# Rework of the last block's schedule, pair buffers and load waits in the DLRM tower kernel

A Trainium2 kernel in raw Bass, reviewed for correctness before it was run.

## The reference

~~~python
import numpy as np
import jax
import jax.numpy as jnp
def _softmax(x, axis=-1):
    return jax.nn.softmax(x, axis=axis)
def _gelu(x):
    return jax.nn.gelu(x, approximate=True)
def _silu(x):
    return jax.nn.silu(x)
def _sigmoid(x):
    return jax.nn.sigmoid(x)
def _layernorm(x, axis=-1, eps=1e-05):
    m = jnp.mean(x, axis=axis, keepdims=True)
    v = jnp.var(x, axis=axis, keepdims=True)
    return (x - m) / jnp.sqrt(v + eps)
def _scatter_add(tgt, idx, src, axis=0):
    return tgt.at[idx].add(src)
def _segment_sum(src, seg, n):
    return jax.ops.segment_sum(src, seg, n)
kernel_name = 'mk_dlrm_tower_d1_rec_r8_ea8353'
def setup_inputs(seed: int=0):
    np.random.seed(seed)
    _w = jnp.asarray
    def _rec_inputs():
        import jax
        import jax.numpy as jnp
        _tk = jax.random.key(seed)
        ids = jnp.stack([jax.random.randint(jax.random.fold_in(_tk, 200 + f), (2048,), 0, v, jnp.int32) for f, v in enumerate([1000, 1250, 1250, 1250, 1250, 1000, 1250, 1000, 1250, 125000, 12500, 1000, 1250, 1000, 1000, 1000, 12500, 1250, 1000, 12500, 1250, 12500, 1250, 1000, 12500, 1000])], axis=1)
        tbl_0 = 0.05 * jax.random.normal(jax.random.fold_in(_tk, 500 + 0), (1000, 128), jnp.float32)
        tbl_1 = 0.05 * jax.random.normal(jax.random.fold_in(_tk, 500 + 1), (1250, 128), jnp.float32)
        tbl_2 = 0.05 * jax.random.normal(jax.random.fold_in(_tk, 500 + 2), (1250, 128), jnp.float32)
        tbl_3 = 0.05 * jax.random.normal(jax.random.fold_in(_tk, 500 + 3), (1250, 128), jnp.float32)
        tbl_4 = 0.05 * jax.random.normal(jax.random.fold_in(_tk, 500 + 4), (1250, 128), jnp.float32)
        tbl_5 = 0.05 * jax.random.normal(jax.random.fold_in(_tk, 500 + 5), (1000, 128), jnp.float32)
        tbl_6 = 0.05 * jax.random.normal(jax.random.fold_in(_tk, 500 + 6), (1250, 128), jnp.float32)
        tbl_7 = 0.05 * jax.random.normal(jax.random.fold_in(_tk, 500 + 7), (1000, 128), jnp.float32)
        tbl_8 = 0.05 * jax.random.normal(jax.random.fold_in(_tk, 500 + 8), (1250, 128), jnp.float32)
        tbl_9 = 0.05 * jax.random.normal(jax.random.fold_in(_tk, 500 + 9), (125000, 128), jnp.float32)
        tbl_10 = 0.05 * jax.random.normal(jax.random.fold_in(_tk, 500 + 10), (12500, 128), jnp.float32)
        tbl_11 = 0.05 * jax.random.normal(jax.random.fold_in(_tk, 500 + 11), (1000, 128), jnp.float32)
        tbl_12 = 0.05 * jax.random.normal(jax.random.fold_in(_tk, 500 + 12), (1250, 128), jnp.float32)
        tbl_13 = 0.05 * jax.random.normal(jax.random.fold_in(_tk, 500 + 13), (1000, 128), jnp.float32)
        tbl_14 = 0.05 * jax.random.normal(jax.random.fold_in(_tk, 500 + 14), (1000, 128), jnp.float32)
        tbl_15 = 0.05 * jax.random.normal(jax.random.fold_in(_tk, 500 + 15), (1000, 128), jnp.float32)
        tbl_16 = 0.05 * jax.random.normal(jax.random.fold_in(_tk, 500 + 16), (12500, 128), jnp.float32)
        tbl_17 = 0.05 * jax.random.normal(jax.random.fold_in(_tk, 500 + 17), (1250, 128), jnp.float32)
        tbl_18 = 0.05 * jax.random.normal(jax.random.fold_in(_tk, 500 + 18), (1000, 128), jnp.float32)
        tbl_19 = 0.05 * jax.random.normal(jax.random.fold_in(_tk, 500 + 19), (12500, 128), jnp.float32)
        tbl_20 = 0.05 * jax.random.normal(jax.random.fold_in(_tk, 500 + 20), (1250, 128), jnp.float32)
        tbl_21 = 0.05 * jax.random.normal(jax.random.fold_in(_tk, 500 + 21), (12500, 128), jnp.float32)
        tbl_22 = 0.05 * jax.random.normal(jax.random.fold_in(_tk, 500 + 22), (1250, 128), jnp.float32)
        tbl_23 = 0.05 * jax.random.normal(jax.random.fold_in(_tk, 500 + 23), (1000, 128), jnp.float32)
        tbl_24 = 0.05 * jax.random.normal(jax.random.fold_in(_tk, 500 + 24), (12500, 128), jnp.float32)
        tbl_25 = 0.05 * jax.random.normal(jax.random.fold_in(_tk, 500 + 25), (1000, 128), jnp.float32)
        _rk = jax.random.fold_in(_tk, 7)
        r_bottom_output = -0.000520686 + 1.00062 * jax.random.normal(jax.random.fold_in(_rk, 101), (2048, 128), jnp.float32)
        W_top1 = 0.0456912 * jax.random.normal(jax.random.fold_in(_tk, 801), (479, 512), jnp.float32)
        W_top2 = 0.0441942 * jax.random.normal(jax.random.fold_in(_tk, 802), (512, 256), jnp.float32)
        W_top3 = 0.0625 * jax.random.normal(jax.random.fold_in(_tk, 803), (256, 1), jnp.float32)
        b_top1 = jnp.zeros((512,), jnp.float32)
        b_top2 = jnp.zeros((256,), jnp.float32)
        return (r_bottom_output, ids, tbl_0, tbl_1, tbl_2, tbl_3, tbl_4, tbl_5, tbl_6, tbl_7, tbl_8, tbl_9, tbl_10, tbl_11, tbl_12, tbl_13, tbl_14, tbl_15, tbl_16, tbl_17, tbl_18, tbl_19, tbl_20, tbl_21, tbl_22, tbl_23, tbl_24, tbl_25, W_top1, b_top1, W_top2, b_top2, W_top3)
    r_bottom_output, ids, tbl_0, tbl_1, tbl_2, tbl_3, tbl_4, tbl_5, tbl_6, tbl_7, tbl_8, tbl_9, tbl_10, tbl_11, tbl_12, tbl_13, tbl_14, tbl_15, tbl_16, tbl_17, tbl_18, tbl_19, tbl_20, tbl_21, tbl_22, tbl_23, tbl_24, tbl_25, W_top1, b_top1, W_top2, b_top2, W_top3 = _rec_inputs()
    def _L0_rec_setup():
        import jax, jax.numpy as jnp
        import numpy as np
        NUM_FEATURES = 27
        _TRIU_I, _TRIU_J = np.triu_indices(NUM_FEATURES, k=1)
        key = jax.random.key(seed)
        k1, k2 = jax.random.split(key)
        bottom_output = jax.random.normal(k1, (2048, 128), dtype=jnp.float32)
        embeddings = jax.random.normal(k2, (2048, 26, 128), dtype=jnp.float32)
        return {'bottom_output': bottom_output, 'embeddings': embeddings}
    _L0_rec_all = _L0_rec_setup()
    _L0_rec_in = {k: v for k, v in _L0_rec_all.items() if k in ()}
    del _L0_rec_all
    return {'r_bottom_output': r_bottom_output, 'ids': ids, 'tbl_0': tbl_0, 'tbl_1': tbl_1, 'tbl_2': tbl_2, 'tbl_3': tbl_3, 'tbl_4': tbl_4, 'tbl_5': tbl_5, 'tbl_6': tbl_6, 'tbl_7': tbl_7, 'tbl_8': tbl_8, 'tbl_9': tbl_9, 'tbl_10': tbl_10, 'tbl_11': tbl_11, 'tbl_12': tbl_12, 'tbl_13': tbl_13, 'tbl_14': tbl_14, 'tbl_15': tbl_15, 'tbl_16': tbl_16, 'tbl_17': tbl_17, 'tbl_18': tbl_18, 'tbl_19': tbl_19, 'tbl_20': tbl_20, 'tbl_21': tbl_21, 'tbl_22': tbl_22, 'tbl_23': tbl_23, 'tbl_24': tbl_24, 'tbl_25': tbl_25, 'W_top1': W_top1, 'b_top1': b_top1, 'W_top2': W_top2, 'b_top2': b_top2, 'W_top3': W_top3}
def reference(r_bottom_output, ids, tbl_0, tbl_1, tbl_2, tbl_3, tbl_4, tbl_5, tbl_6, tbl_7, tbl_8, tbl_9, tbl_10, tbl_11, tbl_12, tbl_13, tbl_14, tbl_15, tbl_16, tbl_17, tbl_18, tbl_19, tbl_20, tbl_21, tbl_22, tbl_23, tbl_24, tbl_25, W_top1, b_top1, W_top2, b_top2, W_top3):
    import jax
    import jax.numpy as jnp
    def _L0_rec_ref(bottom_output, embeddings):
        import jax, jax.numpy as jnp
        import numpy as np
        NUM_FEATURES = 27
        _TRIU_I, _TRIU_J = np.triu_indices(NUM_FEATURES, k=1)
        all_emb = jnp.concatenate([bottom_output[:, None, :], embeddings], axis=1)
        gram = jnp.einsum('bfd,bgd->bfg', all_emb, all_emb)
        return gram[:, _TRIU_I, _TRIU_J]
    e = jnp.stack([tbl_0[ids[:, 0]], tbl_1[ids[:, 1]], tbl_2[ids[:, 2]], tbl_3[ids[:, 3]], tbl_4[ids[:, 4]], tbl_5[ids[:, 5]], tbl_6[ids[:, 6]], tbl_7[ids[:, 7]], tbl_8[ids[:, 8]], tbl_9[ids[:, 9]], tbl_10[ids[:, 10]], tbl_11[ids[:, 11]], tbl_12[ids[:, 12]], tbl_13[ids[:, 13]], tbl_14[ids[:, 14]], tbl_15[ids[:, 15]], tbl_16[ids[:, 16]], tbl_17[ids[:, 17]], tbl_18[ids[:, 18]], tbl_19[ids[:, 19]], tbl_20[ids[:, 20]], tbl_21[ids[:, 21]], tbl_22[ids[:, 22]], tbl_23[ids[:, 23]], tbl_24[ids[:, 24]], tbl_25[ids[:, 25]]], axis=1)
    z = _L0_rec_ref(r_bottom_output, e)
    z = z.reshape(z.shape[0], -1)
    h = jnp.concatenate([z, r_bottom_output], axis=1)
    h = jnp.maximum(h @ W_top1 + b_top1, 0.0)
    h = jnp.maximum(h @ W_top2 + b_top2, 0.0)
    y = h @ W_top3
    return y
_drawn_inputs = setup_inputs
def setup_inputs(seed=0):
    import zlib
    import numpy as np
    out = dict(_drawn_inputs(seed))
    spreads = {'b_top1': (0.0, 0.1), 'b_top2': (0.0, 0.1)}
    factors = {}
    for name, (base, spread) in spreads.items():
        noise = np.random.default_rng([zlib.crc32(name.encode()), seed]).standard_normal(out[name].shape)
        drawn = base * np.exp(spread * noise) if base else spread * noise
        out[name] = jnp.asarray(drawn.astype(out[name].dtype))
    for name, factor in factors.items():
        out[name] = (out[name] * factor).astype(out[name].dtype)
    return out
~~~

## The kernel before

This version passed the check below.

~~~python
from contextlib import ExitStack
import numpy as np
import concourse.bass as bass
from concourse import mybir
F32 = mybir.dt.float32
F16 = mybir.dt.float16
F32R = mybir.dt.float32r
I32 = mybir.dt.int32
ALU = mybir.AluOpType
ACT = mybir.ActivationFunctionType
P = 128
BATCH = 2048
D = 128
NTAB = 26
NF = NTAB + 1
FP = 32
TILES = BATCH // P
TB = 2
BLOCKS = TILES // TB
NB = TB * P
S = 4
Q = P // S
QB = TB * Q
UQ = 16
UNITS = Q // UQ
K = (NF - 1) // 2
FC = 9
PC = FC * K
NC = NF // FC
GW = NF + K
H1, H2 = 512, 256
V = 1000
VP = 125
VC = V // VP
SPLIT = 2
PICKED = [0, 5, 7, 11, 13, 14, 15]
X = len(PICKED)
TABLE_AT = [f for f in range(NTAB) if f not in PICKED] + PICKED
R = NF - X
ORDER = [0] + [f + 1 for f in TABLE_AT]
def cut(start, sizes, end):
    out = []
    for n in sizes:
        out.append(range(start, start + n))
        start += n
    assert start == end
    return out
ROWS = cut(0, [4, 4, 4, 4, 3, 1], R)
PICKS = cut(R, [2, 2, 2, 1], NF)
NR, NP = len(ROWS), len(PICKS)
HOT = 2
assert NP % HOT == 0
STEPS = [("gram", 1, 0), ("rows", 0, 0), ("gram", 1, 1), ("pick", 0), ("rows", 0, 1), ("pick", 1),
         ("rows", 0, 2), ("pick", 2), ("rows", 0, 3), ("pick", 3), ("rows", 0, 4), ("rows", 0, 5),
         ("dense", 1), ("gram", 0, 0), ("rows", 1, 0), ("gram", 0, 1), ("rows", 1, 1),
         ("rows", 1, 2), ("dense", 2), ("rows", 1, 3), ("rows", 1, 4), ("rows", 1, 5), ("dense", 3)]
LAST_STEPS = STEPS[:STEPS.index(("dense", 1)) + 1] + [
    ("gram", 0, 0), ("bottom", 0), ("rows", 1, 0), ("gram", 0, 1), ("dense", 2), ("rows", 1, 1), ("rows", 1, 2),
    ("dense", 3), ("rows", 1, 3), ("rows", 1, 4), ("dense", 1, 0), ("rows", 1, 5)]
GROUP_AT = {step: n for n, step in enumerate(s for s in STEPS if s[0] in ("pick", "rows"))}
GROUPS = len(GROUP_AT)
RING = 4
assert GROUPS % RING == 0
assert list(GROUP_AT) == [s for s in LAST_STEPS if s[0] in ("pick", "rows")]
FEAT_START = [min(GROUP_AT["rows", t, 0], GROUP_AT["pick", 0]) for t in range(TB)]
FEAT_END = [max(GROUP_AT["rows", t, NR - 1], GROUP_AT["pick", NP - 1]) + 1 for t in range(TB)]
ROWS_END = [GROUP_AT["rows", t, NR - 1] + 1 for t in range(TB)]
MLP = 7
RUNS = BLOCKS + 1
SP_SAMPLES, ACT_SAMPLES, POOL_SAMPLES = (0, 1), (2,), (3,)
def pair_rows():
    rows = []
    for f in range(NF):
        for k in range(1, K + 1):
            a, b = sorted((ORDER[f], ORDER[(f + k) % NF]))
            rows.append(a * NF - a * (a + 1) // 2 + b - a - 1)
    return rows
def wait(eng, sem, value):
    if isinstance(value, int) and value <= 0:
        return
    eng.wait_ge(sem, value)
def tower(nc, bottom, idx_rows, idx_cols, tables, w1p, w1b, b1, w2, b2, w3, consts, out):
    with ExitStack() as ctx:
        def sb(name, shape, dt=F32):
            return ctx.enter_context(nc.sbuf_tensor(name, shape, dt))
        def sem(name):
            return ctx.enter_context(nc.semaphore(name))
        const = sb("const", [P, P + VC])
        ident = const[:, 0:P]
        w1p_sb = sb("w1p_sb", [PC, NC, H1])
        w1b_sb = sb("w1b_sb", [P, H1])
        w2_sb = sb("w2_sb", [P, H1 // P, H2])
        w3_sb = sb("w3_sb", [P, H2 // P])
        b1_sb = sb("b1_sb", [P, H1 // P])
        b2_sb = sb("b2_sb", [P, H2 // P])
        parts = sb("parts", [VP, X, SPLIT, VC, D], F32R)
        raw = [sb(f"raw{n}", [VP, VC, D]) for n in range(2)]
        idx = [sb(f"idx{t}", [P, R - 1], I32) for t in range(TB)]
        rows = [sb(f"rows{t}", [P, R, D]) for t in range(TB)]
        feat = [sb(f"feat{t}", [P, Q, S, FP]) for t in range(TB)]
        ids32 = sb("ids32", [P, X * NB], I32)
        ids16 = sb("ids16", [P, X * NB], F16)
        onehot = [sb(f"onehot{h}", [VP, VC, 2 * NB], F32R) for h in range(HOT)]
        gram = sb("gram", [P, NF, QB])
        gram_last = gram[:, :, :].rearrange("p g q -> p (g q)").rearrange("p (t g q) -> p t g q", t=TB, g=NF)
        pairs = sb("pairs", [PC, NC, S, QB])
        pairs_last = pairs[:, :, :, :].rearrange("p c s q -> p (c s q)")\
            .rearrange("p (t c s q) -> p t c s q", t=TB, c=NC, s=S)
        botT = sb("botT", [P, S, TB, Q])
        h1 = sb("h1", [P, H1 // P, NB])
        h2 = sb("h2", [P, H2 // P, NB])
        y = sb("y", [1, BLOCKS, NB])
        scratch = nc.dram_tensor("scratch", (BLOCKS - 1, P, GW, QB), F32, kind="Internal").ap()
        scratch_last = nc.dram_tensor("scratch_last", (TB, P, GW, Q), F32, kind="Internal").ap()
        turn_ps = ctx.enter_context(nc.psum_tensor("turn_ps", [P, RING, 4, P], F32))
        gram_ps = ctx.enter_context(nc.psum_tensor("gram_ps", [P, 2, 512], F32))
        mlp_ps = ctx.enter_context(nc.psum_tensor("mlp_ps", [P, 2, 2, NB], F32))
        const_in = sem("const_in")
        weights_in = sem("weights_in")
        raw_in = [sem(f"raw_in{n}") for n in range(2)]
        split = sem("split")
        part_lo = sem("part_lo")
        pad_zero = sem("pad_zero")
        idx_in = [sem(f"idx_in{t}") for t in range(TB)]
        bottom_in = [sem(f"bottom_in{t}") for t in range(TB)]
        ids_in = sem("ids_in")
        gathered = [[sem(f"gathered{t}_{k}") for k in range(NR)] for t in range(TB)]
        tile_open = sem("tile_open")
        group_done = sem("group_done")
        group_out = sem("group_out")
        ids_fp16 = sem("ids_fp16")
        onehot_done = sem("onehot_done")
        unit_done = sem("unit_done")
        unit_out = sem("unit_out")
        gram_stored = sem("gram_stored")
        pairs_in = [sem(f"pairs_in{c}") for c in range(NC)]
        last_pairs_in = [sem(f"last_pairs_in{c}") for c in range(NC)]
        last_pairs_pool = [sem(f"last_pairs_pool{c}") for c in range(NC)]
        bot_done = sem("bot_done")
        mlp_done = sem("mlp_done")
        mlp_out = sem("mlp_out")
        y_stored = sem("y_stored")
        block = ctx.enter_context(nc.Block())
        def pair_rows_of(scratch_of, c, s):
            flat = scratch_of[s * FP:(s + 1) * FP, :, :].rearrange("f g q -> (f g) q")
            at = FC * c * (GW + 1) + 1
            return flat[at:at + FC * (GW + 1), :].rearrange("(f g) n -> f g n", g=GW + 1)[:, 0:K, :]
        def load_last_pairs(eng, samples, loaded):
            eng.wait_ge(gram_stored, 2 * 16 * RUNS)
            for c in range(NC):
                for s in samples:
                    eng.dma_start(pairs_last[:, TB - 1, c, s, :], pair_rows_of(scratch_last[TB - 1], c, s))\
                        .then_inc(loaded[c], 16)
        @block.sync
        def _(sp):
            def load_ids(b):
                wait(sp, ids_fp16, b)
                sp.dma_start(ids32[:, :], idx_cols[b].to_broadcast((P, X * NB))).then_inc(ids_in, 16)
            def load_tile(b, t):
                T = TB * b + t
                wait(sp, group_done, GROUPS * (b - 1) + ROWS_END[t])
                sp.dma_start(idx[t][:, :], idx_rows[T]).then_inc(idx_in[t], 16)
                sp.dma_start(rows[t][:, 0, :], bottom[T]).then_inc(bottom_in[t], 16)
            def store_gram(units, gram_of, scratch_of):
                sp.wait_ge(unit_out, units)
                sp.dma_start(scratch_of[:, 0:NF, :], gram_of).then_inc(gram_stored, 16)
                sp.dma_start(scratch_of[:, NF:GW, :], gram_of[:, 0:K, :]).then_inc(gram_stored, 16)
            def load_pairs(run, pairs_of, scratch_of):
                sp.wait_ge(gram_stored, 2 * 16 * (run + 1))
                sp.wait_ge(bot_done, run + 1)
                for c in range(NC):
                    for s in range(S):
                        sp.dma_start(pairs_of(c, s), pair_rows_of(scratch_of, c, s)).then_inc(pairs_in[c], 16)
            def store_block(b):
                store_gram(TB * UNITS * (b + 1), gram[:, :, :], scratch[b])
            def load_block(b):
                load_pairs(b, lambda c, s: pairs[:, c, s, :], scratch[b])
            def store_y(blocks, samples, runs):
                sp.wait_ge(mlp_out, MLP * runs)
                sp.dma_start(out[:, blocks, samples], y[:, blocks, samples]).then_inc(y_stored, 16)
            def load_raw(n):
                wait(sp, part_lo, n - 1)
                sp.dma_start(raw[n % 2][:, :, :], tables[PICKED[n]].rearrange("(c p) d -> p c d", p=VP))\
                    .then_inc(raw_in[n % 2], 16)
            load_tile(0, 0)
            load_ids(0)
            sp.dma_start(const[:, :], consts).then_inc(const_in, 16)
            load_raw(0)
            load_raw(1)
            load_tile(0, 1)
            for n in range(2, X):
                load_raw(n)
            for dst, src in ((w1p_sb, w1p), (w1b_sb, w1b), (w2_sb, w2), (w3_sb, w3), (b1_sb, b1), (b2_sb, b2)):
                sp.dma_start(dst[:], src).then_inc(weights_in, 16)
            load_ids(1)
            load_tile(1, 0)
            with sp.Fori(1, BLOCKS - 1) as i:
                load_tile(i, 1)
                store_block(i - 1)
                load_ids(i + 1)
                load_block(i - 1)
                load_tile(i + 1, 0)
            load_tile(BLOCKS - 1, 1)
            store_block(BLOCKS - 2)
            load_block(BLOCKS - 2)
            for t in range(TB):
                store_gram(TB * UNITS * (BLOCKS - 1) + UNITS * (t + 1), gram_last[:, t, :, :], scratch_last[t])
                if t == 0:
                    load_pairs(BLOCKS - 1, lambda c, s: pairs_last[:, 0, c, s, :], scratch_last[0])
            load_last_pairs(sp, SP_SAMPLES, last_pairs_in)
            store_y(slice(0, BLOCKS - 1), slice(0, NB), BLOCKS - 1)
            store_y(slice(BLOCKS - 1, BLOCKS), slice(0, P), BLOCKS)
            store_y(slice(BLOCKS - 1, BLOCKS), slice(P, NB), RUNS)
            sp.wait_ge(y_stored, 16 * 3)
        @block.gpsimd
        def _(pool):
            def gather_tile(b, t):
                pool.wait_ge(idx_in[t], 16 * (b + 1))
                wait(pool, group_done, GROUPS * (b - 1) + ROWS_END[t])
                pool.sem_inc(tile_open, 1)
                for k, group in enumerate(ROWS):
                    for j in group:
                        if j == 0:
                            continue
                        pool.indirect_dma_start(
                            rows[t][:, j, :], None, tables[TABLE_AT[j - 1]],
                            bass.IndirectOffsetOnAxis(ap=idx[t][:, j - 1:j], axis=0)).then_inc(gathered[t][k], 16)
            for t in range(TB):
                gather_tile(0, t)
            with pool.Fori(1, BLOCKS) as i:
                for t in range(TB):
                    gather_tile(i, t)
            pool.wait_ge(bot_done, BLOCKS)
            load_last_pairs(pool, POOL_SAMPLES, last_pairs_pool)
        @block.tensor
        def _(pe):
            def group_slot(b, n):
                wait(pe, group_out, GROUPS * b + n - RING + 1)
            def turn_rows(b, t, k):
                n = GROUP_AT["rows", t, k]
                group_slot(b, n)
                if k == 0:
                    pe.wait_ge(bottom_in[t], 16 * (b + 1))
                loads = len([j for j in ROWS[k] if j])
                pe.wait_ge(gathered[t][k], 16 * loads * (b + 1))
                for a, j in enumerate(ROWS[k]):
                    last = pe.transpose(turn_ps[:, n % RING, a, :], rows[t][:, j, :], ident)
                last.then_inc(group_done, 1)
            def pick_rows(b, g):
                n = GROUP_AT["pick", g]
                group_slot(b, n)
                pe.wait_ge(onehot_done, NP * b + g + 1)
                for a, j in enumerate(PICKS[g]):
                    x = j - R
                    if isinstance(b, int) and b == 0:
                        pe.wait_ge(part_lo, x + 1)
                    for c in range(VC):
                        for m in range(SPLIT):
                            last = pe.matmul(turn_ps[:, n % RING, 2 * a:2 * a + 2, :], parts[:, x, m, c, :],
                                             onehot[g % HOT][:, c, a * NB:(a + 1) * NB],
                                             start=(c == 0 and m == 0), stop=(c == VC - 1 and m == SPLIT - 1))
                last.then_inc(group_done, 1)
            def gram_unit(b, t, u):
                T = TB * b + t
                if u == 0:
                    pe.wait_ge(group_out, GROUPS * b + FEAT_END[t])
                wait(pe, unit_out, UNITS * T + u - 1)
                for r in range(UQ):
                    for s in range(S):
                        last = pe.matmul(gram_ps[s * FP:(s + 1) * FP, u % 2, r * NF:(r + 1) * NF],
                                         feat[t][:, u * UQ + r, s, :], feat[t][:, u * UQ + r, s, 0:NF],
                                         start=(r == 0), stop=True, skip_group_check=True)
                last.then_inc(unit_done, 1)
            def dense(run, layer, t=None):
                n = NB if t is None else P
                if layer == 1:
                    pe.wait_ge(bot_done, run + 1)
                    if t is not None:
                        pe.wait_ge(mlp_out, MLP * run)
                    if isinstance(run, int) and run == 0:
                        pe.wait_ge(weights_in, 16 * 6)
                    bot = botT[:, :, :, :].rearrange("d s t q -> d (s t q)") if t is None else botT[:, :, t, :]
                    for j in range(4):
                        pe.matmul(mlp_ps[:, j // 2, j % 2, 0:n], w1b_sb[:, j * P:(j + 1) * P], bot,
                                  start=(j % 2 == 0), stop=False, skip_group_check=True)
                    for c in range(NC):
                        if t == TB - 1:
                            pe.wait_ge(last_pairs_in[c], 16 * (S - len(POOL_SAMPLES)))
                            pe.wait_ge(last_pairs_pool[c], 16 * len(POOL_SAMPLES))
                        else:
                            pe.wait_ge(pairs_in[c], 16 * S * (run + 1))
                        chunk = pairs[:, c, :, :] if t is None else pairs_last[:, t, c, :, :]
                        for j in range(4):
                            last = pe.matmul(mlp_ps[:, j // 2, j % 2, 0:n], w1p_sb[:, c, j * P:(j + 1) * P],
                                             chunk.rearrange("p s q -> p (s q)"),
                                             start=False, stop=(c == NC - 1), skip_group_check=True)
                            if c == NC - 1:
                                last.then_inc(mlp_done, 1)
                elif layer == 2:
                    for j in range(2):
                        for c in range(4):
                            if j == 0:
                                pe.wait_ge(mlp_out, MLP * run + max(2, c + 1))
                            last = pe.matmul(mlp_ps[:, j, 0, 0:n], w2_sb[:, c, j * P:(j + 1) * P], h1[:, c, 0:n],
                                             start=(c == 0), stop=(c == 3))
                        last.then_inc(mlp_done, 1)
                else:
                    for c in range(2):
                        pe.wait_ge(mlp_out, MLP * run + 5 + c)
                        last = pe.matmul(mlp_ps[0:1, 0, 0, 0:n], w3_sb[:, c:c + 1], h2[:, c, 0:n],
                                         start=(c == 0), stop=(c == 1))
                    last.then_inc(mlp_done, 1)
            def first_block():
                for kind, *step in STEPS:
                    if kind == "pick":
                        pick_rows(0, *step)
                    elif kind == "rows":
                        turn_rows(0, *step)
                    elif kind == "gram" and step[0] == 0:
                        gram_unit(0, *step)
            def block_steps(b, steps):
                for kind, *step in steps:
                    if kind == "pick":
                        pick_rows(b, *step)
                    elif kind == "rows":
                        turn_rows(b, *step)
                    elif kind == "gram":
                        gram_unit(b - step[0], *step)
                    elif kind == "dense":
                        dense(b - 1 if len(step) == 1 else b, *step)
            pe.wait_ge(const_in, 16)
            pe.wait_ge(pad_zero, TB)
            first_block()
            with pe.Fori(1, BLOCKS - 1) as i:
                block_steps(i, STEPS)
            block_steps(BLOCKS - 1, LAST_STEPS)
            for u in range(UNITS):
                gram_unit(BLOCKS - 1, 1, u)
            for layer in (2, 3):
                dense(BLOCKS - 1, layer, 0)
            for layer in (1, 2, 3):
                dense(RUNS - 1, layer, 1)
        @block.scalar
        def _(act):
            def feat_free(b, n, t):
                if n == FEAT_START[t]:
                    wait(act, unit_done, UNITS * (TB * (b - 1) + t + 1))
                    wait(act, bot_done, b)
            def rows_copy(b, t, k):
                n, group = GROUP_AT["rows", t, k], ROWS[k]
                act.wait_ge(group_done, GROUPS * b + n + 1)
                feat_free(b, n, t)
                act.activation(feat[t][:, :, :, group.start:group.stop].rearrange("d q s f -> d f s q"),
                               turn_ps[:, n % RING, 0:len(group), :].rearrange("d f (s q) -> d f s q", s=S),
                               ACT.Copy).then_inc(group_out, 1)
            def picks_copy(b, g):
                n, group = GROUP_AT["pick", g], PICKS[g]
                bank = turn_ps[:, n % RING, 0:TB * len(group), :].rearrange("d (f t) n -> d t f n", t=TB)
                act.wait_ge(group_done, GROUPS * b + n + 1)
                for t in range(TB):
                    feat_free(b, n, t)
                    last = act.activation(feat[t][:, :, :, group.start:group.stop].rearrange("d q s f -> d f s q"),
                                          bank[:, t, :, :].rearrange("d f (s q) -> d f s q", s=S), ACT.Copy)
                last.then_inc(group_out, 1)
            def copy_group(b, kind, step):
                if kind == "rows":
                    rows_copy(b, *step)
                elif kind == "pick":
                    picks_copy(b, *step)
            def bottom_copy(run, groups, tiles):
                act.wait_ge(group_out, groups)
                for t in tiles:
                    last = act.activation(botT[:, :, t, :], feat[t][:, :, :, 0].rearrange("d q s -> d s q"), ACT.Copy)
                last.then_inc(bot_done, 1)
            def dense_copy(run, layer, t=None):
                n = NB if t is None else P
                for j in {1: range(4), 2: range(4, 6), 3: range(6, 7)}[layer]:
                    act.wait_ge(mlp_done, MLP * run + (j // 2 * 2 + 2 if layer == 1 else j + 1))
                    if layer == 1:
                        last = act.activation(h1[:, j, 0:n], mlp_ps[:, j // 2, j % 2, 0:n], ACT.Relu,
                                              bias=b1_sb[:, j:j + 1])
                    elif layer == 2:
                        last = act.activation(h2[:, j - 4, 0:n], mlp_ps[:, j - 4, 0, 0:n], ACT.Relu,
                                              bias=b2_sb[:, j - 4:j - 3])
                    elif t is None:
                        last = act.activation(y[0:1, run, :].rearrange("p (t s q) -> p s t q", s=S, t=TB),
                                              mlp_ps[0:1, 0, 0, :].rearrange("p (s t q) -> p s t q", s=S, t=TB),
                                              ACT.Copy)
                    else:
                        last = act.activation(y[0:1, BLOCKS - 1, t * P:(t + 1) * P], mlp_ps[0:1, 0, 0, 0:P], ACT.Copy)
                    last.then_inc(mlp_out, 1)
            def first_block():
                for kind, *step in STEPS:
                    copy_group(0, kind, step)
                bottom_copy(0, GROUPS, range(TB))
            def block_steps(b, steps):
                for kind, *step in steps:
                    copy_group(b, kind, step)
                    if kind == "dense":
                        dense_copy(b - 1 if len(step) == 1 else b, *step)
                    elif kind == "bottom":
                        bottom_copy(b, GROUPS * b + FEAT_END[0], step)
            first_block()
            act.wait_ge(weights_in, 16 * 6)
            with act.Fori(1, BLOCKS - 1) as i:
                block_steps(i, STEPS)
                bottom_copy(i, GROUPS * (i + 1), range(TB))
            block_steps(BLOCKS - 1, LAST_STEPS)
            bottom_copy(RUNS - 1, GROUPS * BLOCKS, (1,))
            load_last_pairs(act, ACT_SAMPLES, last_pairs_in)
            for layer in (2, 3):
                dense_copy(BLOCKS - 1, layer, 0)
            for layer in (1, 2, 3):
                dense_copy(RUNS - 1, layer, 1)
        @block.vector
        def _(dve):
            def ids_convert(b):
                dve.wait_ge(ids_in, 16 * (b + 1))
                wait(dve, onehot_done, NP * b)
                dve.tensor_copy(ids16[:, :], ids32[:, :]).then_inc(ids_fp16, 1)
            def onehots(b, g):
                group = PICKS[g]
                if g == 0:
                    dve.wait_ge(ids_fp16, b + 1)
                if g < HOT:
                    wait(dve, group_done, GROUPS * (b - 1) + GROUP_AT["pick", g + NP - HOT] + 1)
                else:
                    dve.wait_ge(group_done, GROUPS * b + GROUP_AT["pick", g - HOT] + 1)
                for c in range(VC):
                    last = dve.tensor_scalar(onehot[g % HOT][:, c, 0:len(group) * NB],
                                             ids16[0:VP, (group.start - R) * NB:(group.stop - R) * NB],
                                             const[0:VP, P + c:P + c + 1], None, ALU.is_equal)
                last.then_inc(onehot_done, 1)
            def gram_copy(T, t, gram_of):
                if t == 0:
                    wait(dve, gram_stored, 16 * T)
                for u in range(UNITS):
                    dve.wait_ge(unit_done, UNITS * T + u + 1)
                    dve.tensor_copy(gram_of[:, :, u * UQ:(u + 1) * UQ].rearrange("p g q -> p q g"),
                                    gram_ps[:, u % 2, 0:UQ * NF].rearrange("p (q g) -> p q g", g=NF))\
                       .then_inc(unit_out, 1)
            for t in range(TB):
                dve.memset(feat[t][:, :, :, NF:FP], 0.0).then_inc(pad_zero, 1)
            dve.wait_ge(const_in, 16)
            def cut_table(n):
                whole = raw[n % 2]
                dve.wait_ge(raw_in[n % 2], 16 * (n // 2 + 1))
                dve.tensor_copy(parts[:, n, 0, :, :], whole[:, :, :]).then_inc(split, 1)
                dve.wait_ge(split, n + 1)
                dve.tensor_tensor(parts[:, n, 1, :, :], whole[:, :, :], parts[:, n, 0, :, :], ALU.subtract)\
                   .then_inc(part_lo, 1)
            ids_convert(0)
            for g in range(NP):
                onehots(0, g)
                for j in PICKS[g]:
                    cut_table(j - R)
            gram_copy(0, 0, gram[:, :, 0:Q])
            with dve.Fori(1, BLOCKS - 1) as i:
                ids_convert(i)
                for g in range(HOT):
                    onehots(i, g)
                gram_copy(2 * i - 1, 1, gram[:, :, Q:QB])
                for g in range(HOT, NP):
                    onehots(i, g)
                gram_copy(2 * i, 0, gram[:, :, 0:Q])
            ids_convert(BLOCKS - 1)
            for g in range(HOT):
                onehots(BLOCKS - 1, g)
            gram_copy(TILES - 3, 1, gram[:, :, Q:QB])
            for g in range(HOT, NP):
                onehots(BLOCKS - 1, g)
            for t in range(TB):
                gram_copy(TILES - TB + t, t, gram_last[:, t, :, :])
def kernel(**inputs):
    import concourse.bacc as bacc
    from concourse.bass_utils import run_bass_kernel_spmd
    nc = bacc.Bacc("TRN2", target_bir_lowering=False, num_devices=1)
    arrays = {}
    def given(name, a):
        a = np.ascontiguousarray(a)
        arrays[name] = a
        return nc.dram_tensor(name, a.shape, mybir.dt.from_np(a.dtype), kind="ExternalInput").ap()
    ids = np.asarray(inputs["ids"])
    w1 = np.asarray(inputs["W_top1"])
    npairs = NF * K
    bottom = given("bottom", np.asarray(inputs["r_bottom_output"]).reshape(TILES, P, D))
    idx_rows = given("idx_rows", ids[:, TABLE_AT[:R - 1]].reshape(TILES, P, R - 1))
    idx_cols = given("idx_cols", ids[:, PICKED].reshape(BLOCKS, NB, X).transpose(0, 2, 1).reshape(BLOCKS, 1, X * NB))
    tables = [given(f"tbl_{f}", inputs[f"tbl_{f}"]) for f in range(NTAB)]
    w1p = given("w1p", w1[pair_rows()].reshape(NC, PC, H1).transpose(1, 0, 2))
    w1b = given("w1b", w1[npairs:])
    b1 = given("b1", np.asarray(inputs["b_top1"]).reshape(H1 // P, P).T)
    w2 = given("w2", np.asarray(inputs["W_top2"]).reshape(H1 // P, P, H2).transpose(1, 0, 2))
    b2 = given("b2", np.asarray(inputs["b_top2"]).reshape(H2 // P, P).T)
    w3 = given("w3", np.asarray(inputs["W_top3"]).reshape(H2 // P, P).T)
    consts = np.zeros((P, P + VC), np.float32)
    consts[:, 0:P] = np.eye(P)
    consts[:, P:] = np.arange(P)[:, None] + VP * np.arange(VC)[None, :]
    consts = given("consts", consts)
    out = nc.dram_tensor("out", (1, BLOCKS, NB), F32, kind="ExternalOutput").ap()
    tower(nc, bottom, idx_rows, idx_cols, tables, w1p, w1b, b1, w2, b2, w3, consts, out)
    r = run_bass_kernel_spmd(nc, [arrays], core_ids=[0])
    return r.results[0]["out"].reshape(BATCH, 1)
~~~

## The change

The change shortens the kernel's tail. In the last block the Tensor engine computes the first tile's Gram units before the dense layers of the previous block, so the first tile's Gram store can start earlier. The last two tiles get SBUF pair buffers of their own instead of views of `pairs`, so their loads no longer wait for `bot_done`. The Activation queue's share of the final pair loads moves to the GpSimd queue.

~~~diff
--- before.py
+++ after.py
@@ -53,11 +53,11 @@
 STEPS = [("gram", 1, 0), ("rows", 0, 0), ("gram", 1, 1), ("pick", 0), ("rows", 0, 1), ("pick", 1),
          ("rows", 0, 2), ("pick", 2), ("rows", 0, 3), ("pick", 3), ("rows", 0, 4), ("rows", 0, 5),
          ("dense", 1), ("gram", 0, 0), ("rows", 1, 0), ("gram", 0, 1), ("rows", 1, 1),
          ("rows", 1, 2), ("dense", 2), ("rows", 1, 3), ("rows", 1, 4), ("rows", 1, 5), ("dense", 3)]
-LAST_STEPS = STEPS[:STEPS.index(("dense", 1)) + 1] + [
-    ("gram", 0, 0), ("bottom", 0), ("rows", 1, 0), ("gram", 0, 1), ("dense", 2), ("rows", 1, 1), ("rows", 1, 2),
-    ("dense", 3), ("rows", 1, 3), ("rows", 1, 4), ("dense", 1, 0), ("rows", 1, 5)]
+LAST_STEPS = STEPS[:STEPS.index(("dense", 1))] + [
+    ("gram", 0, 0), ("rows", 1, 0), ("gram", 0, 1), ("dense", 1), ("bottom", 0), ("rows", 1, 1), ("rows", 1, 2),
+    ("dense", 2), ("rows", 1, 3), ("dense", 3), ("rows", 1, 4), ("dense", 1, 0), ("rows", 1, 5)]
 GROUP_AT = {step: n for n, step in enumerate(s for s in STEPS if s[0] in ("pick", "rows"))}
 GROUPS = len(GROUP_AT)
 RING = 4
 assert GROUPS % RING == 0
@@ -66,9 +66,9 @@
 FEAT_END = [max(GROUP_AT["rows", t, NR - 1], GROUP_AT["pick", NP - 1]) + 1 for t in range(TB)]
 ROWS_END = [GROUP_AT["rows", t, NR - 1] + 1 for t in range(TB)]
 MLP = 7
 RUNS = BLOCKS + 1
-SP_SAMPLES, ACT_SAMPLES, POOL_SAMPLES = (0, 1), (2,), (3,)
+SP_SAMPLES, POOL_SAMPLES = (0, 1), (2, 3)
 def pair_rows():
     rows = []
     for f in range(NF):
         for k in range(1, K + 1):
@@ -103,10 +103,9 @@
         onehot = [sb(f"onehot{h}", [VP, VC, 2 * NB], F32R) for h in range(HOT)]
         gram = sb("gram", [P, NF, QB])
         gram_last = gram[:, :, :].rearrange("p g q -> p (g q)").rearrange("p (t g q) -> p t g q", t=TB, g=NF)
         pairs = sb("pairs", [PC, NC, S, QB])
-        pairs_last = pairs[:, :, :, :].rearrange("p c s q -> p (c s q)")\
-            .rearrange("p (t c s q) -> p t c s q", t=TB, c=NC, s=S)
+        pairs_last = [sb(f"pairs_last{t}", [PC, NC, S, Q]) for t in range(TB)]
         botT = sb("botT", [P, S, TB, Q])
         h1 = sb("h1", [P, H1 // P, NB])
         h2 = sb("h2", [P, H2 // P, NB])
         y = sb("y", [1, BLOCKS, NB])
@@ -148,9 +147,9 @@
         def load_last_pairs(eng, samples, loaded):
             eng.wait_ge(gram_stored, 2 * 16 * RUNS)
             for c in range(NC):
                 for s in samples:
-                    eng.dma_start(pairs_last[:, TB - 1, c, s, :], pair_rows_of(scratch_last[TB - 1], c, s))\
+                    eng.dma_start(pairs_last[TB - 1][:, c, s, :], pair_rows_of(scratch_last[TB - 1], c, s))\
                         .then_inc(loaded[c], 16)
         @block.sync
         def _(sp):
             def load_ids(b):
@@ -166,15 +165,15 @@
                 sp.dma_start(scratch_of[:, 0:NF, :], gram_of).then_inc(gram_stored, 16)
                 sp.dma_start(scratch_of[:, NF:GW, :], gram_of[:, 0:K, :]).then_inc(gram_stored, 16)
             def load_pairs(run, pairs_of, scratch_of):
                 sp.wait_ge(gram_stored, 2 * 16 * (run + 1))
-                sp.wait_ge(bot_done, run + 1)
                 for c in range(NC):
                     for s in range(S):
                         sp.dma_start(pairs_of(c, s), pair_rows_of(scratch_of, c, s)).then_inc(pairs_in[c], 16)
             def store_block(b):
                 store_gram(TB * UNITS * (b + 1), gram[:, :, :], scratch[b])
             def load_block(b):
+                sp.wait_ge(bot_done, b + 1)
                 load_pairs(b, lambda c, s: pairs[:, c, s, :], scratch[b])
             def store_y(blocks, samples, runs):
                 sp.wait_ge(mlp_out, MLP * runs)
                 sp.dma_start(out[:, blocks, samples], y[:, blocks, samples]).then_inc(y_stored, 16)
@@ -205,9 +204,9 @@
             load_block(BLOCKS - 2)
             for t in range(TB):
                 store_gram(TB * UNITS * (BLOCKS - 1) + UNITS * (t + 1), gram_last[:, t, :, :], scratch_last[t])
                 if t == 0:
-                    load_pairs(BLOCKS - 1, lambda c, s: pairs_last[:, 0, c, s, :], scratch_last[0])
+                    load_pairs(BLOCKS - 1, lambda c, s: pairs_last[0][:, c, s, :], scratch_last[0])
             load_last_pairs(sp, SP_SAMPLES, last_pairs_in)
             store_y(slice(0, BLOCKS - 1), slice(0, NB), BLOCKS - 1)
             store_y(slice(BLOCKS - 1, BLOCKS), slice(0, P), BLOCKS)
             store_y(slice(BLOCKS - 1, BLOCKS), slice(P, NB), RUNS)
@@ -229,9 +228,8 @@
                 gather_tile(0, t)
             with pool.Fori(1, BLOCKS) as i:
                 for t in range(TB):
                     gather_tile(i, t)
-            pool.wait_ge(bot_done, BLOCKS)
             load_last_pairs(pool, POOL_SAMPLES, last_pairs_pool)
         @block.tensor
         def _(pe):
             def group_slot(b, n):
@@ -288,9 +286,9 @@
                             pe.wait_ge(last_pairs_in[c], 16 * (S - len(POOL_SAMPLES)))
                             pe.wait_ge(last_pairs_pool[c], 16 * len(POOL_SAMPLES))
                         else:
                             pe.wait_ge(pairs_in[c], 16 * S * (run + 1))
-                        chunk = pairs[:, c, :, :] if t is None else pairs_last[:, t, c, :, :]
+                        chunk = pairs[:, c, :, :] if t is None else pairs_last[t][:, c, :, :]
                         for j in range(4):
                             last = pe.matmul(mlp_ps[:, j // 2, j % 2, 0:n], w1p_sb[:, c, j * P:(j + 1) * P],
                                              chunk.rearrange("p s q -> p (s q)"),
                                              start=False, stop=(c == NC - 1), skip_group_check=True)
@@ -406,9 +404,8 @@
                 block_steps(i, STEPS)
                 bottom_copy(i, GROUPS * (i + 1), range(TB))
             block_steps(BLOCKS - 1, LAST_STEPS)
             bottom_copy(RUNS - 1, GROUPS * BLOCKS, (1,))
-            load_last_pairs(act, ACT_SAMPLES, last_pairs_in)
             for layer in (2, 3):
                 dense_copy(BLOCKS - 1, layer, 0)
             for layer in (1, 2, 3):
                 dense_copy(RUNS - 1, layer, 1)
~~~

## The check

The check is the build for the chip, then a run in the instruction-level simulator with its race detector on. The run must end, and the outputs must be finite and agree with the reference within bounds. The ways it can end:

A. it passes
B. a data race: two accesses to the same memory (SBUF, PSUM or DRAM) that nothing orders, a PSUM bank conflict among them
C. a semaphore race: a wait that different increments can meet, or an increment or clear that is not ordered with a wait and can change what the wait sees
D. deadlock or hang: instructions wait on each other for ever, whether the build finds the cycle, the simulator stops, or the run times out
E. NaN or inf turns up in an output or on the way
F. wrong values: finite, but they differ from the reference by more than the check allows
G. a read of memory that was never written or still holds another tile's data, or an access out of bounds
H. the build refuses the kernel: no space, an operand or instruction that the hardware rules do not allow, or a check of the builder such as low-precision accumulation
I. the chip stops the program with an error

## The review, before the run

**SBUF space.** The old allocations sum to about 200,664 bytes per partition. The largest are `parts` at 57,344, `feat` and `onehot` at 32,768 each, and `rows` at 20,480. The two new `pairs_last` tensors add 2 × 1,536, giving about 203,736. That is below about 208 KiB.

**Group order.** `LAST_STEPS` keeps the pick/rows order, so the assert against `GROUP_AT` holds. Ring waits still resolve: rows(1,4) is n=14 and needs `group_out` 112+11=123, which is the copy of rows(1,0).

**Deadlock.** PE's `dense(6,1)` needs `pairs_in` 448. That needs `load_block(6)`, `bot_done` 7 and `unit_out` 28, all produced earlier. `dense(7,1,0)` needs `pairs_in` 512 and `bot_done` 8, and neither depends on anything later in PE's stream. No cycle was found.

**botT.** ACT runs `dense_copy(6,1)`, which waits for all four `mlp_done` increments, before `("bottom", 0)` overwrites `botT[:, :, 0, :]`. PE has finished reading by then. Safe.

**mlp_ps, h1, h2.** `dense(6,1)` waits for `bot_done` 7, which follows the layer-3 copy of run 5. `dense(7,1,0)` waits for `mlp_out` 49. Safe.

**Final tile loads.** `last_pairs_in[c]` gets two SP loads (32), and PE waits for 16·(4−2)=32. `last_pairs_pool[c]` gets two Pool loads (32), and PE waits for 32. Both queues first wait for `gram_stored` 288, the full total. The destination is private, so dropping Pool's `bot_done` wait is safe.

**gram and scratch_last.** DVE's `gram_copy(14, 0, …)` still waits for `gram_stored` 224. The first last-tile load waits for 256 before the second store is issued. Safe.

**pairs_in: the least trusted place.** `load_pairs` no longer contains `sp.wait_ge(bot_done, run + 1)`. Only `load_block` keeps it. The bytes are now private, but the last `load_pairs(BLOCKS - 1, …)` still does `.then_inc(pairs_in[c], 16)` on the semaphores that `load_block(BLOCKS - 2)` uses.

PE's `dense(6,1)` waits for `pairs_in[c]` ≥ 16·4·7 = 448, while run 7 takes the count on to 512. The wait is sound if no run-7 increment can arrive before it has passed.

Previously two paths ensured that. `bot_done` 8 came after ACT's copies of `dense(6,1)`. PE also ran `("dense", 1)` before `("gram", 0, 0)`, so `unit_out` 30 implied that the wait had passed.

Both paths are gone:
- PE now issues `("gram", 0, 0)` and `("gram", 0, 1)` before `("dense", 1)`.
- DVE copies those units and `unit_out` reaches 30.
- SP stores, waits for `gram_stored` 256, and issues the run-7 loads. None of these waits involves `pairs_in` or `dense(6,1)`.

SP itself never waits for its run-6 pair loads. Issue order on its queue does not help. The Trainium skill's "DMA: Bandwidth & Descriptors" page says that completion is not FIFO per issuing engine, and that two in-flight DMAs sharing a semaphore can satisfy a wait before the earlier one has landed. For example, 384 from runs 0–5, three run-6 loads (48) and one run-7 load (16) make 448 as well.

In practice the store round trip probably lets run 6 finish first, so the values would likely be right. A race detector that works from ordering should still object to the shared semaphore. The rest of the kernel never leaves such a partial wait: `raw_in`, `idx_in` and `gathered` are split, and every reuse is ordered after the preceding wait. The main way to pass is a detector that treats one queue's DMAs as completing in order, or one that judges only the timing that occurred.

**Numerics, shapes.** `pairs_last[t][:, c, :, :]` flattens to [117, 128] as before. Arithmetic and dtypes are unchanged.

A 20%, B 6%, C 67%, D 2%, E 0.5%, F 1.5%, G 1%, H 1.5%, I 0.5%.

Forecast: C

## The result

The version failed with a semaphore race.

~~~text
SemaphoreRace: SP (I-235) increments semaphore 132:pairs_in0 from 448 to 464 and is not ordered after PE (I-1855)'s wait for it >= 448, which can be met by SP (I-219) (incremented it to 400), SP (I-220) (incremented it to 416), SP (I-221) (incremented it to 432), SP (I-222) (incremented it to 448) and also by SP (I-220) (incremented it to 416), SP (I-221) (incremented it to 432), SP (I-222) (incremented it to 448) and this update: on hardware the wait may pass after either.
~~~

## The repair

A later version passed the same check. Against the failing version:

~~~diff
--- before.py
+++ after.py
@@ -133,7 +133,7 @@
         unit_out = sem("unit_out")
         gram_stored = sem("gram_stored")
         pairs_in = [sem(f"pairs_in{c}") for c in range(NC)]
-        last_pairs_in = [sem(f"last_pairs_in{c}") for c in range(NC)]
+        last_pairs_in = [[sem(f"last_pairs_in{t}_{c}") for c in range(NC)] for t in range(TB)]
         last_pairs_pool = [sem(f"last_pairs_pool{c}") for c in range(NC)]
         bot_done = sem("bot_done")
         mlp_done = sem("mlp_done")
@@ -164,16 +164,16 @@
                 sp.wait_ge(unit_out, units)
                 sp.dma_start(scratch_of[:, 0:NF, :], gram_of).then_inc(gram_stored, 16)
                 sp.dma_start(scratch_of[:, NF:GW, :], gram_of[:, 0:K, :]).then_inc(gram_stored, 16)
-            def load_pairs(run, pairs_of, scratch_of):
+            def load_pairs(run, pairs_of, scratch_of, bottoms, loaded):
                 sp.wait_ge(gram_stored, 2 * 16 * (run + 1))
+                wait(sp, bot_done, bottoms)
                 for c in range(NC):
                     for s in range(S):
-                        sp.dma_start(pairs_of(c, s), pair_rows_of(scratch_of, c, s)).then_inc(pairs_in[c], 16)
+                        sp.dma_start(pairs_of(c, s), pair_rows_of(scratch_of, c, s)).then_inc(loaded[c], 16)
             def store_block(b):
                 store_gram(TB * UNITS * (b + 1), gram[:, :, :], scratch[b])
             def load_block(b):
-                sp.wait_ge(bot_done, b + 1)
-                load_pairs(b, lambda c, s: pairs[:, c, s, :], scratch[b])
+                load_pairs(b, lambda c, s: pairs[:, c, s, :], scratch[b], b + 1, pairs_in)
             def store_y(blocks, samples, runs):
                 sp.wait_ge(mlp_out, MLP * runs)
                 sp.dma_start(out[:, blocks, samples], y[:, blocks, samples]).then_inc(y_stored, 16)
@@ -205,8 +205,9 @@
             for t in range(TB):
                 store_gram(TB * UNITS * (BLOCKS - 1) + UNITS * (t + 1), gram_last[:, t, :, :], scratch_last[t])
                 if t == 0:
-                    load_pairs(BLOCKS - 1, lambda c, s: pairs_last[0][:, c, s, :], scratch_last[0])
-            load_last_pairs(sp, SP_SAMPLES, last_pairs_in)
+                    load_pairs(BLOCKS - 1, lambda c, s: pairs_last[0][:, c, s, :], scratch_last[0], 0,
+                               last_pairs_in[0])
+            load_last_pairs(sp, SP_SAMPLES, last_pairs_in[1])
             store_y(slice(0, BLOCKS - 1), slice(0, NB), BLOCKS - 1)
             store_y(slice(BLOCKS - 1, BLOCKS), slice(0, P), BLOCKS)
             store_y(slice(BLOCKS - 1, BLOCKS), slice(P, NB), RUNS)
@@ -282,11 +283,13 @@
                         pe.matmul(mlp_ps[:, j // 2, j % 2, 0:n], w1b_sb[:, j * P:(j + 1) * P], bot,
                                   start=(j % 2 == 0), stop=False, skip_group_check=True)
                     for c in range(NC):
-                        if t == TB - 1:
-                            pe.wait_ge(last_pairs_in[c], 16 * (S - len(POOL_SAMPLES)))
+                        if t is None:
+                            pe.wait_ge(pairs_in[c], 16 * S * (run + 1))
+                        elif t == 0:
+                            pe.wait_ge(last_pairs_in[0][c], 16 * S)
+                        else:
+                            pe.wait_ge(last_pairs_in[1][c], 16 * len(SP_SAMPLES))
                             pe.wait_ge(last_pairs_pool[c], 16 * len(POOL_SAMPLES))
-                        else:
-                            pe.wait_ge(pairs_in[c], 16 * S * (run + 1))
                         chunk = pairs[:, c, :, :] if t is None else pairs_last[t][:, c, :, :]
                         for j in range(4):
                             last = pe.matmul(mlp_ps[:, j // 2, j % 2, 0:n], w1p_sb[:, c, j * P:(j + 1) * P],
~~~

## Why

**The shared semaphore.** Two sets of loads raise `pairs_in[c]` by the same line, `.then_inc(pairs_in[c], 16)` in `load_pairs`. Each run adds 16·4 = 64 per chunk. With BLOCKS = 8, `load_block(BLOCKS - 2)` is run 6 and takes `pairs_in0` from 384 to 448. The call for tile 0 of the last block, `load_pairs(BLOCKS - 1, …)`, is run 7 and takes it from 448 to 512. PE's wait `pe.wait_ge(pairs_in[c], 16 * S * (run + 1))` in `dense(6, 1)` asks for 448.

**The message.** I-219 to I-222 raise the semaphore to 400, 416, 432 and 448, which are run 6's four loads of chunk 0. Counting on in SP's code gives eight more pair loads (223–230), the `unit_out` wait, two gram stores and the `gram_stored` wait (231–234). I-235 is then run 7's first load of chunk 0, from 448 to 464, as the tool says. The four loads from I-219 meet the wait. So would I-220, I-221, I-222 and I-235 together, with I-219 still unfinished.

**What used to order it.** Before the change, either of two paths put run 7's loads after PE's wait.
- `sp.wait_ge(bot_done, run + 1)` asked for 8. ACT reaches 8 at `("bottom", 0)`, after its copies of `dense(6, 1)`, which wait for `mlp_done` from PE matmuls that follow the wait.
- PE ran `("dense", 1)` before `("gram", 0, 0)`, so `unit_out` ≥ 30, needed by the gram store, implied that the wait had passed.

The change cut both. `load_pairs` lost its `bot_done` wait, kept only in `load_block`. `LAST_STEPS` now has both tile-0 gram units before `("dense", 1)`. SP reaches I-235 through `unit_out` 30 and `gram_stored` 256; neither depends on PE's wait, and SP never waits on `pairs_in`. By the code, keeping either path would have left the increment ordered.

Runs 0 to 6 are safe among themselves. `load_block(b)` still waits for `bot_done` b+1, which ACT raises after the copies of the previous run's dense layers.

**The repair.** The lines that remove the fault are these:
- `last_pairs_in` becomes one list per tile.
- `load_pairs` takes `loaded` and increments `loaded[c]`; run 7 passes `last_pairs_in[0]`.
- PE's `t == 0` branch waits for `last_pairs_in[0][c]` ≥ 16·S = 64.

`pairs_in` then ends at 448 and no later load can contribute to that wait. This is a cure: the count reaches 448 only when all of run 6's loads of that chunk have landed. The reordered schedule and the early load both stay.

Other lines do not bear on the fault. The `bottoms` argument moves the `bot_done` wait back inside `load_pairs`, but for run 7 it is 0 and `wait` returns at once. `load_block` waits for the same values as before, in another order. `last_pairs_in[1]` and `16 * len(SP_SAMPLES)` keep the last tile's counts at 32. The private `pairs_last` buffers and the dropped Pool wait stay, and the repaired version passed with them.

Putting `sp.wait_ge(bot_done, run + 1)` back for run 7 should also order the increment, but may delay those loads (not run).

**Not settled.** The run stopped at the race, so it does not show whether the values came out right, nor whether I-219 could in practice finish after I-235.

## On a chip

Harm is not to be expected: it would need one of run 6's pair loads (in the printed case the first load of chunk 0) to land late, so that PE passes its wait and multiplies stale `pairs` data for block 6, with no error. The Trainium skill's page "DMA: Bandwidth & Descriptors" says that DMA completion is not FIFO per issuing engine and that two in-flight DMAs that share a semaphore can satisfy a wait early, but also that an increment lands only after every earlier write from that SDMA engine, and SP waits for the full count of the 128-partition gram stores before I-235. By that last rule run 6's loads should have landed before I-235 is issued; nothing shown measures it.

## The review in hindsight

The review was right on both the letter and the place. The deciding step was to ask what still ordered run 7's increments after the 448 wait once the buffers were private: "The bytes are now private, but the last `load_pairs(BLOCKS - 1, …)` still does `.then_inc(pairs_in[c], 16)`". It then found both former paths, `bot_done` 8 and PE's order of `("dense", 1)` before `("gram", 0, 0)`, and showed that each was gone.

Its sum, 384 + 48 + 16 = 448, is the alternative set that the tool printed: I-220, I-221, I-222 and I-235. It also did not take SP's issue order for completion order.

The places it closed as safe, among them `botT`, the last tile's 32/32 counts and Pool's dropped `bot_done` wait, agree with the repaired version, which left them in substance unchanged and passed.

## What to carry to other kernels

When a load gets a private buffer so that a wait can be dropped, check the semaphore it increments as well as the bytes it writes: the dropped wait may also have kept its increments out of an earlier threshold. For each wait on a counting DMA semaphore, ask whether any increment beyond the threshold can be issued before the wait has passed; issue order on one queue does not rule it out. When compute steps are reordered, look again at the orderings that other engines got only from the old program order. Loads that may be in flight together and are waited for separately need separate semaphores.
